# A change to a kernel

A Trainium2 kernel in raw Bass. Each change is traced through the code before it is run; then its result is given, and at the end why.

## The inputs

From the reference program:

~~~python
kernel_name = 'mk_gnn_preln_d2_gnn_r8_d6ea26'
~~~

The reference program's inputs, by name, type and shape:

~~~text
x: float32 [12500, 96]
src: int32 [400000]
dst: int32 [400000]
edge_attr_32: float32 [400000, 32]
edge_weight: float32 [400000]
L0_gnn_mW1: float32 [128, 96]
L0_gnn_mb1: float32 [96]
L0_gnn_mW2: float32 [96, 96]
L0_gnn_mb2: float32 [96]
L0_gnn_gW1: float32 [128, 96]
L0_gnn_gb1: float32 [96]
L0_gnn_gW2: float32 [96, 1]
L0_gnn_gb2: float32 [1]
L0_gnn_uW1: float32 [192, 96]
L0_gnn_ub1: float32 [96]
L0_gnn_uW2: float32 [96, 96]
L0_gnn_ub2: float32 [96]
L0_gnn_ln_g: float32 [96]
L0_gnn_ln_b: float32 [96]
L1_gnn_W0: float32 [96, 96]
L1_gnn_b0: float32 [96]
L1_gnn_W1: float32 [96, 96]
L1_gnn_b1: float32 [96]
L1_gnn_Wr0: float32 [96, 96]
L1_gnn_br0: float32 [96]
L1_gnn_Wr1: float32 [96, 96]
L1_gnn_br1: float32 [96]
~~~

## The kernel

This version passes the check below. Parts that the changes do not touch are left out, as marked.

~~~python
import contextlib
import concourse.bass as bass
import concourse.mybir as mybir
from concourse.alu_op_type import AluOpType as ALU
F32 = mybir.dt.float32
I32 = mybir.dt.int32
BF16 = mybir.dt.bfloat16
F16 = mybir.dt.float16
ACT = mybir.ActivationFunctionType
AX = mybir.AxisListType
N = 12500
E = 400000
D = 96
ED = 32
P = 128
EPS = 1e-5
TILES_PER_CHUNK = 7
CHUNK = P * TILES_PER_CHUNK
CHUNKS = -(-N // CHUNK)
NODES = CHUNKS * CHUNK
CF = TILES_PER_CHUNK * D
QUAD = 4
GROUP = 8
QUADS_PER_ITER = 4
# ... lines 25 to 31 left out
WINDOW = 64
WINDOW_LOG2 = 6
ACC = NODES + WINDOW
# ... lines 35 to 38 left out
GB = GROUPS // 4
# ... lines 40 to 48 left out
HALF = CHUNK // 2
HALVES = 2 * CHUNKS
BLOCKS = CHUNKS * TILES_PER_CHUNK
FAN = 7
# ... lines 53 to 72 stand in the diff
HALF_BLOCKS = BLOCKS // 2
# ... lines 74 to 77 left out
PIECE_BLOCKS = BLOCKS // PIECES
PIECE_Z = PIECE_BLOCKS * QUAD_FANS
HALF_PIECES = PIECES // 2
# ... lines 81 to 87 stand in the diff
ADD_PARTS = 6
ADD_PART = SIDE // ADD_PARTS
LATE_GROUPS = SIDE_TILES // GROUP
MASKED = MAIN_TILES - SIDE_TILES
PASSES = 2 * (N // WINDOW + 1)
# ... lines 93 to 103 stand in the diff
UPD_ROWS = D + 3
def after(engine, semaphore, value):
    if not (isinstance(value, int) and value <= 0):
        engine.wait_ge(semaphore, value)
# ... lines 108 to 115 left out
LN_CENTRE = 3
LN_STATS = 6
FIRST_READ = 4
FIRST_STEPS = FIRST_READ + 3
SRC_COPIES = 6
DEG_STEPS = 4
SECOND_X1 = 3
SECOND_CENTRED = SECOND_X1 + LN_CENTRE
SECOND_STEPS = SECOND_CENTRED + 2
COMB_READ = 1
COMB_STEPS = 2
def build(nc, io):
    ctx = contextlib.ExitStack()
    with ctx:
        def sb(name, shape, dt=F32):
            return ctx.enter_context(nc.sbuf_tensor(name, shape, dt))
        def ps(name, columns):
            return ctx.enter_context(nc.psum_tensor(name, [P, columns], F32))
        def sem(name):
            return ctx.enter_context(nc.semaphore(name))
        def dram(name, shape):
            return nc.dram_tensor(name, shape, F32).ap()
        def sb_in(phase, name, shape, dt=F32):
            return phase.enter_context(nc.sbuf_tensor(name, shape, dt))
        src_table = dram("src_table", [CHUNKS, P, TILES_PER_CHUNK * H2])
        conv_table = [dram(f"conv_table{l}", [CHUNKS, P, CF]) for l in range(2)]
# ... lines 142 to 152 stand in the diff
        conv_rows = [t.rearrange("c p (k f) -> (c p k) f", f=D) for t in conv_table]
        acc = sb("acc", [P, ACC])
# ... lines 155 to 172 left out
        with contextlib.ExitStack() as conv_phase:
            hot_own = [sb_in(conv_phase, f"conv_hot{b}", [P, GROUP * WINDOW]) for b in range(2)]
            feat_half = sb_in(conv_phase, "feat_half", [D, HALF])
# ... lines 176 to 182 stand in the diff
                never = sb_in(prep_phase, "never", [P, MASKED])
                prep_i = [sb_in(prep_phase, f"prep_i{i}", [P, SLICE], I32) for i in range(3)]
# ... lines 185 to 190 left out
        with contextlib.ExitStack() as node_phase:
            t_c = sb_in(node_phase, "t_c", [P, CHUNK])
            m_c = sb_in(node_phase, "m_c", [P, CF])
            buf_q = sb_in(node_phase, "buf_q", [P, CF])
            h_t = [sb_in(node_phase, f"h_t{p}", [D + 1, CHUNK]) for p in range(2)]
# ... lines 196 to 202 stand in the diff
        base_f = sb("base_f", [P, GROUPS])
# ... lines 204 to 232 left out
        conv_w = [sb(f"conv_w{l}", [D, H2]) for l in range(2)]
# ... lines 234 to 237 left out
        x_c = [sb(f"x_c{p}", [P, CF]) for p in range(2)]
        buf_h = [sb(f"buf_h{p}", [P, CHUNK]) for p in range(2)]
        buf_b = [sb(f"buf_b{p}", [P, CHUNK]) for p in range(2)]
        hid_all = sb("hid", [P, QUADS_PER_ITER * QUAD * H2])
# ... lines 242 to 245 left out
        h_c = [b[:, 0:CF] for b in buf_h]
# ... lines 247 to 250 left out
        scale_c = [b[0:D, :] for b in buf_h]
        add_c = [b[0:D, :] for b in buf_b]
        pre_c = [hid_all[0:D, CHUNK * p:CHUNK * (p + 1)] for p in range(2)]
        mix_s, dinv_c = buf_h[0][0:D, 0:HALF], buf_h[0][0:D, HALF:CHUNK]
        mix_a, mix_c = buf_b[0][0:D, 0:HALF], buf_b[0][0:D, HALF:CHUNK]
        tab_c = s_c0[:, 0:CF]
# ... lines 257 to 273 stand in the diff
        side_base = streams[0:1, 6 * STEP_TILES:6 * STEP_TILES + SIDE].bitcast(I32)
        side_out = streams[0:D, 6 * STEP_TILES + SIDE:6 * STEP_TILES + SIDE + FANS]
# ... lines 276 to 284 left out
        sg = [ps("sg0", 512), ps("sg1", 512)]
# ... lines 286 to 289 left out
        table_ps = [px[:, 0:4 * D], const[:, WINDOW + D:WINDOW + 4 * D]]
# ... lines 291 to 339 left out
        s_feat_src = [sem(f"feat_src_out{p}") for p in range(2)]
        s_feat_in = [sem(f"feat_in{p}") for p in range(2)]
        s_feat_new = [sem(f"feat_new_out{p}") for p in range(2)]
# ... lines 343 to 345 left out
        s_kept_out = [sem(f"hidden_kept{p}") for p in range(2)]
        s_passed = sem("passed")
        s_round = [sem(f"round{p}_open") for p in range(3)]
        s_acc0 = [sem(f"acc_zeroed{p}") for p in range(3)]
        s_up_in = [sem(f"upd_in{p}") for p in range(2)]
# ... lines 351 to 353 left out
        s_first = sem("upd_first_norm")
# ... lines 355 to 359 left out
        s_second = sem("upd_second_norm")
# ... lines 361 to 365 left out
        s_x1_out = sem("x1_out")
        s_dinv_out = sem("dinv_out")
        tb = [{k: sem(f"table{l}_{k}") for k in ("mm", "scaled", "out")} for l in range(2)]
        cv = [{k: sem(f"conv{l}_{k}") for k in
               ("hot", "weighted", "seg", "acc", "shift",
# ... lines 371 to 377 stand in the diff
        cb = [{k: sem(f"comb{l}_{k}") for k in ("in0", "in1", "steps", "kept")} for l in range(2)]
# ... lines 379 to 383 left out
        def tiles(ap, f=D):
            return ap.rearrange("p (k f) -> p k f", f=f)
# ... lines 386 to 389 left out
        def chunk(t, c):
            return t[bass.ds(c, 1), :, :].rearrange("o p f -> (o p) f")
# ... lines 392 to 405 left out
        def table_slot(k):
            if k < 4:
                return pb[:, 512 * (k // 2) + H2 * (k % 2):512 * (k // 2) + H2 * (k % 2 + 1)]
            return sg[(k - 4) // 2][:, H2 * (k % 2):H2 * (k % 2 + 1)]
        TABLE_SLOTS = [(pb[:, 0:2 * H2], 0, 2), (pb[:, 512:512 + 2 * H2], 2, 2),
# ... lines 411 to 416 stand in the diff
            for c in range(begin, 2):
# ... lines 418 to 423 left out
                body(c, c % 2, c // 2)
# ... lines 425 to 434 stand in the diff
            eng.wait_ge(semaphore, value)
            if not isinstance(value, int):
                eng.sem_inc(s_passed, 1)
        def load_rounds(eng):
            return eng.value_load(rounds_i[0:1, 0:1], min_val=1, max_val=N // WINDOW + 1)
        def gathered(it, unit, spared):
# ... lines 441 to 447 stand in the diff
                if round_start:
                    round_start(r)
                iteration(0, n0, True, False, None)
                with eng.Fori(0, SLICES) as c:
                    done = eng.snap(r * SLICES + c)
                    for i in range(SLICE_ITERS):
                        if parts and parts[i]:
# ... lines 455 to 462 stand in the diff
                    it = eng.snap(o + BUILD_FROM)
                    iteration(it, n0 + it, False, False, (o, eng.snap(o0 + o)))
                iteration(ITERS - 1, n0 + (ITERS - 1), False, True, (OCTETS - 1, o0 + (OCTETS - 1)))
                if round_end:
                    round_end(r)
        def load_passes(eng):
            eng.wait_ge(s_passes, 1)
# ... lines 470 to 490 stand in the diff
                                           src[:, k * D:(k + 1) * D], ident[:, :])
            return last
        @block.sync
        def _(sp):
            sp.dma_start(dst_i, io["dst"]).then_inc(s_edges, 16)
            for p in range(2):
                sp.dma_start(x_c[p][:, :], chunk(io["x"], p)).then_inc(s_x_in[p], 16)
# ... lines 498 to 502 left out
            for name, t in (("gate_w2", gate_w2), ("gate_b2", gate_b2), ("ln_g", ln_g), ("ln_b", ln_b)):
                sp.dma_start(t[:, :], io[name].partition_broadcast(P)).then_inc(s_weights, 16)
            sp.dma_start(weight[:, :], io["weight"]).then_inc(s_weights, 16)
            sp.wait_ge(s_pool_const, 1)
            for t in range(QUAD):
                sp.dma_start(w_attr[ED * t:ED * (t + 1), H2 * t:H2 * (t + 1)], io["w_attr"]).then_inc(s_weights, 16)
            sp.wait_ge(s_ready, 1)
# ... lines 510 to 516 stand in the diff
            def source(c, p, pair):
                if not is_at(c, CHUNKS - 2, CHUNKS - 1):
                    sp.wait_ge(s_src, LN_STATS * c + LN_CENTRE)
                    sp.dma_start(x_c[p][:, :], chunk(io["x"], c + 2)).then_inc(s_x_in[p], 16)
# ... lines 521 to 563 left out
            sp.sem_inc(s_prep_out, 16)
            sp.sem_inc(s_built, BUILT_CREDIT)
            sp.sem_inc(s_evac, EVAC_CREDIT)
# ... lines 567 to 591 stand in the diff
            for c in (CHUNKS - 2, CHUNKS - 1):
                store_feat(c, c % 2)
                store_table(c, 0)
            sp.wait_ge(s_dinv, CHUNKS)
# ... lines 596 to 621 stand in the diff
                    sp.dma_start(feat_half[:, :], half_chunk(feat_keep[l], h)).then_inc(s["in"], 16)
                    sp.dma_start(dinv_c, dinv_halves[bass.ds(h, 1), :].partition_broadcast(D)).then_inc(s["in"], 16)
                def store_mix_half(h, s=mx, l=l):
                    sp.dma_start(half_chunk(mix_scale[l], h), mix_s).then_inc(s["out"], 16)
                    sp.dma_start(half_chunk(mix_add[l], h), mix_a).then_inc(s["out"], 16)
                def conv_unit(u, n0, u0, h0, late, mix, more, s=cv[l], m=mx):
                    nu = u0 + u
                    if mix:
                        wait_apart(sp, m["done"], h0 + u * 2 + 1)
                        load_mix_half(u * 2)
# ... lines 632 to 638 stand in the diff
                            load_mix_half(u * 2 + 1)
                    wait_apart(sp, s["added"], nu + SIDE_CREDIT)
                    load_base(u)
                    if mix:
                        wait_apart(sp, m["done"], h0 + u * 2 + 3)
                        store_mix_half(u * 2 + 1)
                sp.sem_inc(cv[l]["seg"], SEG_CREDIT)
                sp.sem_inc(cv[l]["acc"], ACC_CREDIT)
                sp.sem_inc(cv[l]["added"], SIDE_CREDIT)
                sp.sem_inc(cv[l]["eaten"], EATEN_CREDIT)
                sp.sem_inc(cv[l]["out"], OUT_CREDIT)
# ... lines 650 to 666 stand in the diff
                        conv_unit(u, n0, u0, h0, late, True, True)
# ... lines 668 to 670 left out
                    wait_apart(sp, mx["out"], h0 * 32 + (32 * HALVES + 32))
# ... lines 672 to 682 stand in the diff
                def combine(c, p, pair, l=l):
# ... lines 684 to 707 left out
        def _(pool):
# ... lines 709 to 765 left out
            def update(c, p, pair):
# ... lines 767 to 771 left out
                pool.tensor_copy(columns(acc, c, D), zero[0:D, :].to_broadcast([D, CHUNK])).then_inc(s_acc0[1], 1)
                pool.wait_ge(s_second, SECOND_STEPS * c + SECOND_STEPS)
# ... lines 774 to 779 stand in the diff
            for l in range(2):
                pool.wait_ge(tb[l]["out"], 16 * CHUNKS)
# ... lines 782 to 803 stand in the diff
                        gather_step(k, k % 2, k // 2, n0, c0)
# ... lines 805 to 814 stand in the diff
        @block.tensor
        def _(pe):
# ... lines 817 to 821 left out
            for m, bank in ((0, pa), (1, pb)):
                for q in range(4):
                    last = nc.tensor.transpose(bank[0:GB, P * q:P * (q + 1)],
# ... lines 825 to 896 left out
            def hidden(c, p, pair):
                pe.wait_ge(s_feat_in[p], 16 * pair + 16)
                for i in range(2):
                    out = pb[0:D, 512 * i:512 * i + HALF]
                    nc.tensor.matmul(out, upd_top[:, :], feat_in[p][:, HALF * i:HALF * (i + 1)], start=True, stop=False)
                    last = nc.tensor.matmul(out, msg_upd[:, :], half_columns(acc, c, i, D + 1), start=False, stop=True)
                last.then_inc(s_up_u, 1)
            def new_h(c, p):
                pe.wait_ge(s_up_h, c + 1)
# ... lines 906 to 915 stand in the diff
                if not is_at(c, 0):
                    pe.wait_ge(s_first, FIRST_STEPS * (c - 1) + FIRST_READ)
                for k in range(TILES_PER_CHUNK):
                    last = nc.tensor.matmul(node_slot(sg, k, D + 1), node_cols(u_t, k, UPD_ROWS), upd_w2[:, :],
                                            start=True, stop=True)
                last.then_inc(s_up_mm, 1)
# ... lines 922 to 934 left out
            table_rows(CHUNKS - 1, (CHUNKS - 1) % 2, 0)
# ... lines 936 to 953 stand in the diff
                    for b in range(PIECE_BLOCKS):
# ... lines 955 to 977 left out
                with pe.Fori(0, passes) as p:
                    n0, u0 = pe.snap(p * MAIN_GROUPS), pe.snap(p * UNITS)
                    c0 = conv_pass(p, l, passes)
# ... lines 981 to 987 stand in the diff
                    with pe.Fori(MIX_UNITS // 2, UNITS // 2) as v:
                        conv_pair(v, n0, u0, h0, r0, False)
                def combine(c, p, pair, l=l):
# ... lines 991 to 993 left out
                    else:
                        pe.wait_ge(cb[1]["steps"], COMB_STEPS * c + COMB_STEPS)
                        after(pe, s_final, 2 * (c - 1))
                        for k in range(TILES_PER_CHUNK):
                            last = nc.tensor.transpose(node_slot(out_ps[p], k), node_cols(h_t[p], k, D), ident[0:D, 0:D])
# ... lines 999 to 1001 left out
        def _(act):
# ... lines 1003 to 1093 left out
            def prepared(c, done):
                act.wait_ge(s_prep, done * ALL_PREP + sum(PREP_STEPS))
# ... lines 1096 to 1102 stand in the diff
                for i in range(2):
# ... lines 1104 to 1123 left out
            for l in range(2):
# ... lines 1125 to 1142 left out
                def conv_unit(u, w, u0, h0, mix, more, s=cv[l]):
# ... lines 1144 to 1152 left out
                    act.wait_ge(s["added"], nu + SIDE_CREDIT)
                    nc.scalar.activation(side_out, side_ps[w], ACT.Copy,
                                         scale=side_flag[0:D, 0:1]).then_inc(s["out"], 1)
                def conv_pair(v, u0, h0, mix, more=True):
# ... lines 1157 to 1163 stand in the diff
                        conv_pair(v, u0, h0, True)
# ... lines 1165 to 1176 left out
        def _(dve):
# ... lines 1178 to 1416 left out
            def side_places(c, done):
# ... lines 1418 to 1432 left out
                do.wait()
# ... lines 1434 to 1440 stand in the diff
            do.did(v.tensor_scalar(side_diag, ident[:, :], side_all[:, 0:1], None, ALU.mult))
# ... lines 1442 to 1459 left out
            dve.wait_ge(s_rel_out, 32)
# ... lines 1461 to 1471 stand in the diff
                do = Steps(dve, s_first, FIRST_STEPS * c)
# ... lines 1473 to 1475 left out
                dve.wait_ge(s_up_in[p], 32 * pair + 32)
# ... lines 1477 to 1503 left out
            def second_norm(c, p):
# ... lines 1505 to 1520 left out
                assert do.n == SECOND_STEPS
# ... lines 1522 to 1536 stand in the diff
                if l == 0:
# ... lines 1538 to 1544 stand in the diff
                                    ALU.is_equal).then_inc(s["hot"], 1)
                    dve.wait_ge(s["hot"], n + 1)
# ... lines 1547 to 1563 stand in the diff
                    if t0 == 0:
# ... lines 1565 to 1578 left out
                def mix(h, hn, s=mx, l=l):
# ... lines 1580 to 1596 left out
                    v.tensor_tensor(mix_a, mix_a, own, ALU.add).then_inc(s["done"], 1)
                def conv_unit(u, n0, u0, h0, c0, late, with_sides, with_mix, more):
                    nu = dve.snap(u0 + u)
# ... lines 1600 to 1612 stand in the diff
                            mix(h, h0 + h)
                with dve.Fori(0, passes) as p:
                    late = dve.value_load(late_i[0:1, bass.ds(p, 1)], min_val=0, max_val=1)
                    place_windows(Steps(dve, cv[l]["shift"], p * 4), iota_now[:, :], pass_shift[:, bass.ds(p, 1)],
                                  pass_f[:, bass.ds(p, 1)])
                    n0, u0 = dve.snap(p * MAIN_GROUPS), dve.snap(p * UNITS)
                    h0 = dve.snap(conv_pass(p, l, passes) * HALVES)
# ... lines 1620 to 1628 stand in the diff
                        conv_unit(u, n0, u0, h0, c0, late, True, True, True)
# ... lines 1630 to 1636 stand in the diff
                def final(c, p, pair):
# ... lines 1638 to 1644 left out
                def combine(c, p, pair, s=cb[l], l=l):
# ... lines 1646 to 1652 left out
                    if l == 0:
# ... lines 1654 to 1660 stand in the diff
                        if not is_at(c, 0):
                            final(c - 1, 1 - p, pair - (1 - p))
                    assert do.n == COMB_STEPS
                if l == 0:
# ... lines 1665 to 1671 stand in the diff
def kernel(x, src, dst, edge_attr_32, edge_weight, **w):
# ... lines 1673 to 1713 left out
    in_map, io = {}, {}
# ... lines 1715 to 1717 left out
        io[name] = nc.dram_tensor("in_" + name, a.shape, mybir.dt.from_np(a.dtype), kind="ExternalInput").ap()
# ... lines 1719 to 1722 left out
~~~

## The check

Each version is built for the chip and then run in the instruction-level simulator with its race detector on. The run must end, and the outputs must be finite and agree with the reference within bounds. A version can fail by a data race, a semaphore race, a deadlock, NaN or inf, wrong values, a read of memory that it has not written, or a refusal by the build. The simulator fills memory that was never written with NaN and refuses most reads of bytes that still belong to an earlier tile.

## Change 1, to the kernel above

~~~diff
--- before.py
+++ after.py
@@ -53,20 +53,21 @@
 OCTET = 8
 UNIT_QUADS = 18
 SIDE = QUAD * UNIT_QUADS
-UNITS = 18
+UNITS = 20
 SIDE_TILES = SIDE * UNITS
 SIDE_QUADS = SIDE_TILES // QUAD
 OCTETS = SIDE_TILES // OCTET
 MAIN_TILES = TILES - SIDE_TILES
-STEP_GROUPS = 3
-STEP_TILES = STEP_GROUPS * GROUP
+STEP_SIZE = (2, 3)
+PAIR_GROUPS = sum(STEP_SIZE)
+STEP_TILES = max(STEP_SIZE) * GROUP
 UNIT_STEPS = 4
-UNIT_GROUPS = UNIT_STEPS * STEP_GROUPS
+UNIT_GROUPS = UNIT_STEPS // 2 * PAIR_GROUPS
 MAIN_GROUPS = MAIN_TILES // GROUP
 LEAD_GROUPS = MAIN_GROUPS - UNITS * UNIT_GROUPS
-LEAD_STEPS = -(-LEAD_GROUPS // STEP_GROUPS)
-LEAD_SKIP = LEAD_STEPS * STEP_GROUPS - LEAD_GROUPS
+LEAD_STEPS = 5
 STEPS = LEAD_STEPS + UNIT_STEPS * UNITS
+UNIT_SLOTS = [(k, slot) for k in range(LEAD_STEPS, LEAD_STEPS + UNIT_STEPS) for slot in range(STEP_SIZE[k % 2])]
 STEPS_OF = [(STEPS + 1) // 2, STEPS // 2]
 FANS = SIDE * FAN
 QUAD_FANS = QUAD * FAN
@@ -81,7 +82,7 @@
 RING = 4
 RING_TURNS = 2 * PIECES // RING
 MIX_UNITS = HALVES // 2
-MIX_AFTER = (2, 8)
+MIX_AFTER = (2, 6)
 MIX_STEPS_AT = (1, 3)
 TANH_AFTER = (6, 12)
 SEGMENT_AFTER = tuple(-(-(m + 1) * PIECES // UNIT_GROUPS) - 1 for m in range(UNIT_GROUPS))
@@ -93,11 +94,11 @@
 NEVER = 1.0e6
 ROUNDER = 12582912.0
 CONV_SPARED = [min(GROUP - 1, max(0, PAD_TILES - GROUP * b)) for b in range(LEAD_GROUPS)]
-SEG_CREDIT, ACC_CREDIT, SIDE_CREDIT = 2 * STEP_GROUPS, STEP_GROUPS, 1
+SEG_CREDIT, ACC_CREDIT, SIDE_CREDIT = PAIR_GROUPS, PAIR_GROUPS, 1
 BUILT_CREDIT, EVAC_CREDIT, EATEN_CREDIT, OUT_CREDIT = SLOTS, 1, RING, 2
-SLICES = 6
+SLICES = 5
 SLICE = SIDE_TILES // SLICES
-SLICE_ITERS = 4
+SLICE_ITERS = 3
 BUILD_FROM = ITERS - OCTETS
 PREP_STEPS = (18, 6, 8)
 ALL_PREP = sum(PREP_STEPS)
@@ -142,11 +143,11 @@
         h_src = dram("h_src", [CHUNKS, P, CF])
         x1_keep = dram("x1_keep", [CHUNKS, P, CF])
         dinv_rows = dram("dinv_rows", [CHUNKS, P, TILES_PER_CHUNK])
-        mix_scale = [dram(f"mix_scale{l}", [HALVES, D, HALF]) for l in range(2)]
-        mix_add = [dram(f"mix_add{l}", [HALVES, D, HALF]) for l in range(2)]
-        feat_src = dram("feat_src", [HALVES, D, HALF])
+        mix_scale = [dram(f"mix_scale{l}", [D, NODES]) for l in range(2)]
+        mix_add = [dram(f"mix_add{l}", [D, NODES]) for l in range(2)]
+        feat_src = dram("feat_src", [D, NODES])
         adjacency = [dram(f"adjacency{i}", [HALF_PIECES, P, SIDE_QUADS, PIECE_Z]) for i in range(2)]
-        feat_keep = [dram(f"feat_keep{l}", [HALVES, D, HALF]) for l in range(2)]
+        feat_keep = [dram(f"feat_keep{l}", [D, NODES]) for l in range(2)]
         rel_keep = dram("rel_keep", [P, 2 * MAIN_TILES])
         dinv_halves = dinv_rows.rearrange("c (h p) k -> (c h) (p k)", h=2)
         src_rows = src_table.rearrange("c p (k f) -> (c p k) f", f=H2)
@@ -176,7 +177,6 @@
         work_end = sb("work_end", [P, 1752])
         with contextlib.ExitStack() as conv_phase:
             ring = [sb_in(conv_phase, f"ring{i}", [P, UNIT_QUADS, PIECE_Z]) for i in range(RING)]
-            rows_more = sb_in(conv_phase, "rows_more", [P, GROUP * D])
         with contextlib.ExitStack() as edges_phase:
             side_res = sb_in(edges_phase, "side_res", [P, 5, SIDE_TILES])
             with contextlib.ExitStack() as prep_phase:
@@ -196,7 +196,7 @@
             feat_c = [sb_in(node_phase, f"feat_c{p}", [D, CHUNK]) for p in range(2)]
             setup_edges = sb_in(node_phase, "setup_edges", [P, TILES + 2 * GROUPS])
         node_end = sb("node_end", [P, max(5 * SIDE_TILES + 2 * BLOCKS * QUAD_FANS + SLOTS * (2 * P + Z_PAD),
-                                          RING * UNIT_QUADS * PIECE_Z + GROUP * D)])
+                                          RING * UNIT_QUADS * PIECE_Z)])
         feat_space = [sb(f"feat_in{p}", [P, CHUNK]) for p in range(2)]
         feat_in = [t[0:D, :] for t in feat_space]
         side_now = sb("side_now", [P, 5, OCTET])
@@ -257,17 +257,17 @@
         src_ids = [sb(f"src_ids{b}", [P, GROUP], I32) for b in range(GROUPS_PER_ITER)]
         hid = [hid_all[:, QUAD * H2 * s:QUAD * H2 * (s + 1)].rearrange("p (t f) -> p t f", f=H2)
                for s in range(QUADS_PER_ITER)]
-        logit = [sb(f"logit{b}", [P, QUAD]) for b in range(2)]
-        gate_t = [sb(f"gate_t{b}", [P, QUAD]) for b in range(2)]
+        logit = [b[:, CF:CF + QUAD] for b in buf_h]
+        gate_t = [b[:, CF + QUAD:CF + 2 * QUAD] for b in buf_h]
         count_i = hid_all[:, QUAD * H2 * 3:QUAD * H2 * 3 + 2 * Z_PAD].bitcast(I32)
-        rows_own = [hid_all[:, GROUP * D * b:GROUP * D * (b + 1)] for b in range(STEP_GROUPS)]
-        rows_of = [[feat_space[0][:, 0:GROUP * D], rows_own[0], rows_own[1]],
-                   [feat_space[1][:, 0:GROUP * D], rows_own[2], rows_more[:, :]]]
-        hots_of = [[hot_own[0][:, :], x_c[0][:, 0:GROUP * WINDOW], x_c[1][:, 0:GROUP * WINDOW]],
+        rows_own = [hid_all[:, GROUP * D * b:GROUP * D * (b + 1)] for b in range(3)]
+        rows_of = [[feat_space[0][:, 0:GROUP * D], rows_own[0]],
+                   [feat_space[1][:, 0:GROUP * D], rows_own[1], rows_own[2]]]
+        hots_of = [[hot_own[0][:, :], x_c[0][:, 0:GROUP * WINDOW]],
                    [hot_own[1][:, :], buf_h[1][:, 0:GROUP * WINDOW], buf_b[1][:, 0:GROUP * WINDOW]]]
         conv_g = [[t.rearrange("p (t f) -> p t f", f=D) for t in step] for step in rows_of]
         conv_s = [[t.rearrange("p (t w) -> p t w", w=WINDOW) for t in step] for step in hots_of]
-        streams = hid_all[:, STEP_GROUPS * GROUP * D:]
+        streams = hid_all[:, 3 * GROUP * D:]
         conv_ids = [streams[:, STEP_TILES * j:STEP_TILES * (j + 1)].bitcast(I32) for j in range(2)]
         conv_rel = [streams[:, STEP_TILES * j:STEP_TILES * (j + 1)] for j in range(2, 4)]
         conv_wt = [streams[:, STEP_TILES * j:STEP_TILES * (j + 1)] for j in range(4, 6)]
@@ -371,7 +371,7 @@
                 "base", "eaten", "out", "added")} for l in range(2)]
         s_conv_ids = [sem(f"conv_ids{j}_in") for j in range(2)]
         s_conv_edges = [sem(f"conv_edges{j}_in") for j in range(2)]
-        s_rows = [[sem(f"conv_rows{j}{slot}") for slot in range(STEP_GROUPS)] for j in range(2)]
+        s_rows = [[sem(f"conv_rows{j}{slot}") for slot in range(STEP_SIZE[j])] for j in range(2)]
         s_chain = sem("side_chain")
         s_ring = [sem(f"ring{i}_in") for i in range(RING)]
         mx = {k: sem(f"mix_{k}") for k in ("in", "gate", "tanh", "steps", "done", "out")}
@@ -411,6 +411,8 @@
                        (sg[0][:, 0:2 * H2], 4, 2), (sg[1][:, 0:H2], 6, 1)]
         out_ps = [sg, table_ps]
         NODE_SLOTS = [(0, 4), (4, 3)]
+        def rows_ps(l, p):
+            return sg if l == 1 and p == 1 else table_ps
         def node_slot(banks, k, f=D):
             return banks[k // 4][:, f * (k % 4):f * (k % 4 + 1)]
         def over_chunks(eng, body, begin=0):
@@ -425,10 +427,14 @@
         def is_at(c, *chunks):
             return isinstance(c, int) and c in chunks
         def load_feat(queue, c, p):
-            queue.dma_start(in_halves(feat_in[p]), whole_chunk(feat_src, c)).then_inc(s_feat_in[p], 16)
+            queue.dma_start(feat_in[p], whole_chunk(feat_src, c)).then_inc(s_feat_in[p], 16)
+        def load_hidden(queue, c, p):
+            queue.dma_start(h_c[p], chunk(h_src, c)).then_inc(s_up_in[p], 16)
+        def load_nodes(queue, c, p):
+            queue.dma_start(x_c[p][:, :], chunk(io["x"], c)).then_inc(s_up_in[p], 16)
         def load_update(queue, c, p):
-            queue.dma_start(h_c[p], chunk(h_src, c)).then_inc(s_up_in[p], 16)
-            queue.dma_start(x_c[p][:, :], chunk(io["x"], c)).then_inc(s_up_in[p], 16)
+            load_hidden(queue, c, p)
+            load_nodes(queue, c, p)
         def load_x1(queue, c, p):
             queue.dma_start(x_c[p][:, :], chunk(x1_keep, c)).then_inc(s_x1_in[p], 16)
         def wait_apart(eng, semaphore, value):
@@ -441,7 +447,7 @@
             return it * (16 * unit) + 16 * (unit - spared)
         def gathers_back(pool, semaphores, counts, s_round):
             pool.inc_swdge_sem(semaphores, counts, mode="sub").then_inc(s_round, 1)
-        def edge_pass(eng, rounds, iteration, round_end=None, parts=None, round_start=None, alone=0):
+        def edge_pass(eng, rounds, iteration, round_end=None, parts=None, round_start=None, alone=0, ends=None):
             with eng.Fori(0, rounds) as r:
                 n0 = eng.snap(r * ITERS)
                 o0 = eng.snap(r * OCTETS)
@@ -455,8 +461,8 @@
                             parts[i](c, done)
                         it = eng.snap(c * SLICE_ITERS + (1 + i))
                         iteration(it, n0 + it, False, False, None)
-                with eng.Fori(1 + SLICES * SLICE_ITERS, BUILD_FROM) as it:
-                    iteration(it, n0 + it, False, False, None)
+                        if ends and ends[i]:
+                            ends[i](c, done)
                 for o in range(alone):
                     iteration(BUILD_FROM + o, n0 + (BUILD_FROM + o), False, False, (o, o0 + o))
                 with eng.Fori(alone, OCTETS - 1) as o:
@@ -470,21 +476,16 @@
             return eng.value_load(passes_i[0:1, 0:1], min_val=1, max_val=PASSES)
         def conv_pass(p, l, passes):
             return p if l == 0 else passes + p
-        def group_of(k, slot):
-            return k * STEP_GROUPS - LEAD_SKIP + slot
-        def slots_of(k):
-            return range(LEAD_SKIP if isinstance(k, int) and k == 0 else 0, STEP_GROUPS)
+        def group_of(k, slot, u=0):
+            return u * UNIT_GROUPS + (k // 2 * PAIR_GROUPS + k % 2 * STEP_SIZE[0] + slot)
         def rows_gathered(m, j, slot):
-            first = group_of(j, slot)
-            return m * (16 * GROUP) + (16 * (GROUP - CONV_SPARED[first]) if first >= 0 else 0)
+            return m * (16 * GROUP) + 16 * (GROUP - CONV_SPARED[group_of(j, slot)])
         def table_chunk(c, k=0, m=TILES_PER_CHUNK):
             return table_sb[:, bass.ds(c * CF + D * k, D * m)]
         def half_chunk(t, h):
-            return t[bass.ds(h, 1), :, :].rearrange("o d n -> (o d) n")
+            return t[:, bass.ds(h * HALF, HALF)]
         def whole_chunk(t, c):
-            return t[bass.ds(c * 2, 2), :, :].rearrange("h d n -> d h n")
-        def in_halves(ap):
-            return ap.rearrange("d (h n) -> d h n", h=2)
+            return t[:, bass.ds(c * CHUNK, CHUNK)]
         def transposes(src):
             for k in range(TILES_PER_CHUNK):
                 last = nc.tensor.transpose(pa[0:D, 512 * (k // 4) + P * (k % 4):512 * (k // 4) + P * (k % 4 + 1)],
@@ -510,7 +511,7 @@
             rounds = load_rounds(sp)
             def table(c, p):
                 sp.wait_ge(s_src_ht, 4 * c + 4)
-                sp.dma_start(whole_chunk(feat_src, c), in_halves(feat_c[p][:, :])).then_inc(s_feat_src[p], 16)
+                sp.dma_start(whole_chunk(feat_src, c), feat_c[p][:, :]).then_inc(s_feat_src[p], 16)
                 sp.wait_ge(s_src_ev, SRC_COPIES * c + SRC_COPIES)
                 sp.dma_start(chunk(src_table, c), s_c[p][:, :]).then_inc(s_table_out[p], 16)
                 sp.dma_start(chunk(h_src, c), hc_c[p]).then_inc(s_h_out[p], 16)
@@ -567,25 +568,29 @@
             for h in range(2):
                 sp.sem_inc(s_block_out[h], 32)
             edge_pass(sp, rounds, edges, edges_end, round_start=edges_start, alone=2,
-                      parts=(load_side_edges, None, None, keep_side_rel))
+                      parts=(load_side_edges, None, None), ends=(None, None, keep_side_rel))
             def store_table(c, l):
                 sp.wait_ge(tb[l]["scaled"], 2 * c + 2)
                 sp.dma_start(chunk(conv_table[l], c), table_chunk(c)).then_inc(tb[l]["out"], 16)
             def store_feat(c, p):
                 sp.wait_ge(s_up_ht, 4 * c + 4)
-                sp.dma_start(whole_chunk(feat_keep[0], c), in_halves(feat_c[p][:, :])).then_inc(s_feat_new[p], 16)
+                sp.dma_start(whole_chunk(feat_keep[0], c), feat_c[p][:, :]).then_inc(s_feat_new[p], 16)
             def update(c, p, pair):
-                sp.wait_ge(s_second, SECOND_STEPS * c + SECOND_X1)
-                sp.dma_start(chunk(x1_keep, c), x_c[p][:, :]).then_inc(s_x1_out, 16)
-                if not is_at(c, CHUNKS - 2, CHUNKS - 1):
-                    sp.wait_ge(s_second, SECOND_STEPS * c + SECOND_CENTRED)
-                    sp.wait_ge(s_x1_out, 16 * c + 16)
-                    load_update(sp, c + 2, p)
+                further = not is_at(c, CHUNKS - 2, CHUNKS - 1)
+                if further:
                     sp.wait_ge(s_up_u, c + 1)
                     load_feat(sp, c + 2, p)
+                    sp.wait_ge(s_first, FIRST_STEPS * c + FIRST_READ)
+                    load_hidden(sp, c + 2, p)
                 if not is_at(c, 0, 1):
                     store_feat(c - 2, p)
                     store_table(c - 2, 0)
+                sp.wait_ge(s_second, SECOND_STEPS * c + SECOND_X1)
+                sp.dma_start(chunk(x1_keep, c), x_c[p][:, :]).then_inc(s_x1_out, 16)
+                if further:
+                    sp.wait_ge(s_second, SECOND_STEPS * c + SECOND_CENTRED)
+                    sp.wait_ge(s_x1_out, 16 * c + 16)
+                    load_nodes(sp, c + 2, p)
             for p in range(2):
                 sp.wait_ge(s_h_out[p], 16 * (CHUNKS // 2))
             over_chunks(sp, update)
@@ -596,26 +601,23 @@
             sp.dma_start(dinv_rows.rearrange("c p k -> p c k"),
                          dinv[:, :].rearrange("p (c k) -> p c k", k=TILES_PER_CHUNK)).then_inc(s_dinv_out, 16)
             passes = load_passes(sp)
-            sp.wait_ge(s_dinv_out, 16)
-            for p in range(2):
-                sp.wait_ge(s_feat_new[p], 16 * (CHUNKS // 2))
             for l in range(2):
-                def load_ids(j, k, late, skip=0):
-                    sp.dma_start(conv_ids[j][:, GROUP * skip:].rearrange("p (g t) -> p g t", t=GROUP),
-                                 io["src"][bass.ds(late * LATE_GROUPS + group_of(k, skip), STEP_GROUPS - skip), :, :
+                def load_ids(j, k, late, u=0):
+                    sp.dma_start(conv_ids[j][:, 0:GROUP * STEP_SIZE[j]].rearrange("p (g t) -> p g t", t=GROUP),
+                                 io["src"][bass.ds(late * LATE_GROUPS + group_of(k, 0, u), STEP_SIZE[j]), :, :
                                            ].rearrange("g p t -> p g t")).then_inc(s_conv_ids[j], 16)
-                def load_edges(j, k, late, skip=0):
-                    tile0, width = GROUP * group_of(k, skip), GROUP * (STEP_GROUPS - skip)
-                    sp.dma_start(conv_rel[j][:, GROUP * skip:],
+                def load_edges(j, k, late, u=0):
+                    tile0, width = GROUP * group_of(k, 0, u), GROUP * STEP_SIZE[j]
+                    sp.dma_start(conv_rel[j][:, 0:width],
                                  rel_keep[:, bass.ds(late * MAIN_TILES + tile0, width)]).then_inc(s_conv_edges[j], 16)
-                    sp.dma_start(conv_wt[j][:, GROUP * skip:],
+                    sp.dma_start(conv_wt[j][:, 0:width],
                                  io["weight"][:, bass.ds(late * SIDE_TILES + tile0, width)]).then_inc(s_conv_edges[j], 16)
-                def load_step_after(j, m, k, n0, late, s=cv[l]):
-                    for slot in slots_of(k):
+                def load_step_after(j, m, k, n0, late, u=0, s=cv[l]):
+                    for slot in range(STEP_SIZE[j]):
                         wait_apart(sp, s_rows[j][slot], rows_gathered(m, j, slot))
-                    load_ids(j, k + 2, late)
-                    wait_apart(sp, s["weighted"], n0 + group_of(k, STEP_GROUPS))
-                    load_edges(j, k + 2, late)
+                    load_ids(j, k + 2, late, u)
+                    wait_apart(sp, s["weighted"], n0 + group_of(k, STEP_SIZE[j], u))
+                    load_edges(j, k + 2, late, u)
                 def load_base(u, s=cv[l]):
                     sp.dma_start(side_base, io["dst"][0:1, bass.ds(MAIN_TILES + u * SIDE, SIDE)]).then_inc(s["base"], 16)
                 def load_mix_half(h, s=mx, l=l):
@@ -632,7 +634,7 @@
                     for k in range(UNIT_STEPS):
                         if more or k < UNIT_STEPS - 2:
                             step = k + LEAD_STEPS
-                            load_step_after(step % 2, u * 2 + step // 2, u * UNIT_STEPS + step, n0, late)
+                            load_step_after(step % 2, u * 2 + step // 2, step, n0, late, u)
                         if mix and k == 1:
                             wait_apart(sp, m["done"], h0 + u * 2 + 2)
                             store_mix_half(u * 2)
@@ -650,17 +652,17 @@
                 if l == 0:
                     sp.sem_inc(mx["done"], 1)
                     sp.sem_inc(mx["out"], 32)
-                if l == 1:
-                    for p in range(2):
-                        sp.wait_ge(s_kept_out[p], 16 * (CHUNKS // 2))
                 with sp.Fori(0, passes) as p:
                     wait_apart(sp, s_round[l + 1], p + 1)
                     late = sp.value_load(late_i[0:1, bass.ds(p, 1)], min_val=0, max_val=1)
                     n0, u0 = sp.snap(p * MAIN_GROUPS), sp.snap(p * UNITS)
                     h0 = sp.snap(conv_pass(p, l, passes) * HALVES)
                     for k in range(2):
-                        load_ids(k, k, late, LEAD_SKIP if k == 0 else 0)
-                        load_edges(k, k, late, LEAD_SKIP if k == 0 else 0)
+                        load_ids(k, k, late)
+                        load_edges(k, k, late)
+                    sp.wait_ge(s_dinv_out, 16)
+                    for q in range(2):
+                        sp.wait_ge((s_feat_new, s_kept_out)[l][q], 16 * (CHUNKS // 2))
                     for k in range(LEAD_STEPS):
                         load_step_after(k % 2, k // 2, k, n0, late)
                     with sp.Fori(0, MIX_UNITS) as u:
@@ -672,11 +674,11 @@
                 wait_apart(sp, cv[l]["eaten"], passes * (UNITS * PIECES) + EATEN_CREDIT)
                 wait_apart(sp, cv[l]["seg"], passes * MAIN_GROUPS + SEG_CREDIT)
                 def load_mix(c, p, s=cb[l], l=l):
-                    sp.dma_start(in_halves(scale_c[p]), whole_chunk(mix_scale[l], c)).then_inc(s[f"in{p}"], 16)
-                    sp.dma_start(in_halves(add_c[p]), whole_chunk(mix_add[l], c)).then_inc(s[f"in{p}"], 16)
+                    sp.dma_start(scale_c[p], whole_chunk(mix_scale[l], c)).then_inc(s[f"in{p}"], 16)
+                    sp.dma_start(add_c[p], whole_chunk(mix_add[l], c)).then_inc(s[f"in{p}"], 16)
                 def store_kept(c, p):
                     sp.wait_ge(cb[0]["kept"], c + 1)
-                    sp.dma_start(whole_chunk(feat_keep[1], c), in_halves(h_t[p][0:D, :])).then_inc(s_kept_out[p], 16)
+                    sp.dma_start(whole_chunk(feat_keep[1], c), h_t[p][0:D, :]).then_inc(s_kept_out[p], 16)
                 def store_out(c):
                     sp.wait_ge(s_final, 2 * c + 2)
                     sp.dma_start(chunk(io["out"], c), tab_c).then_inc(s_out, 16)
@@ -774,6 +776,7 @@
                 inverse_root(11, 1).then_inc(s_second_pow, 1)
                 if not is_at(c, CHUNKS - 1):
                     x_plus_b(c + 1, 1 - p, pair + p)
+            pool.sem_inc(s_round[1], 1)
             x_plus_b(0, 0, 0)
             over_chunks(pool, update)
             passes = load_passes(pool)
@@ -782,22 +785,21 @@
                 if l == 1:
                     pool.wait_ge(cb[0]["kept"], CHUNKS)
                 def gather_group(n, j, slot, spared, s=cv[l], l=l):
-                    wait_apart(pool, s["seg"], n + (SEG_CREDIT - 2 * STEP_GROUPS + 1))
+                    wait_apart(pool, s["seg"], n + (SEG_CREDIT - PAIR_GROUPS + 1))
                     for t in range(spared, GROUP):
                         col = GROUP * slot + t
                         pool.indirect_dma_start(
                             out=conv_g[j][slot][:, t, :], out_offset=None, in_=conv_rows[l],
                             in_offset=bass.IndirectOffsetOnAxis(ap=conv_ids[j][:, col:col + 1], axis=0),
                         ).then_inc(s_rows[j][slot], 16)
-                def gather_step(k, j, m, n0, c0):
+                def gather_step(k, j, m, n0, c0, u=0):
                     wait_apart(pool, s_conv_ids[j], c0 * (16 * STEPS_OF[j]) + m * 16 + 16)
-                    for slot in slots_of(k):
-                        g = group_of(k, slot)
+                    for slot in range(STEP_SIZE[j]):
+                        g = group_of(k, slot, u)
                         gather_group(n0 + g, j, slot, CONV_SPARED[g] if isinstance(g, int) else 0)
                 def conv_unit(u, n0, c0):
                     for k in range(LEAD_STEPS, LEAD_STEPS + UNIT_STEPS):
-                        gather_step(u * UNIT_STEPS + k, k % 2, u * 2 + k // 2, n0, c0)
-                pool.sem_inc(s_round[l + 1], 1)
+                        gather_step(k, k % 2, u * 2 + k // 2, n0, c0, u)
                 with pool.Fori(0, passes) as p:
                     n0, c0 = pool.snap(p * MAIN_GROUPS), pool.snap(conv_pass(p, l, passes))
                     for k in range(LEAD_STEPS):
@@ -805,10 +807,12 @@
                     with pool.Fori(0, UNITS) as u:
                         conv_unit(u, n0, c0)
                     wait_apart(pool, cv[l]["acc"], n0 + (MAIN_GROUPS + ACC_CREDIT))
-                    every = [(j, slot) for j in range(2) for slot in range(STEP_GROUPS)]
+                    every = [(j, slot) for j in range(2) for slot in range(STEP_SIZE[j])]
                     gathers_back(pool, [s_rows[j][slot] for j, slot in every],
                                  [rows_gathered(STEPS_OF[j] - 1, j, slot) for j, slot in every], s_round[l + 1])
                 if l == 0:
+                    wait_apart(pool, s_round[1], passes + 1)
+                    pool.sem_inc(s_round[2], 1)
                     with pool.Fori(0, CHUNKS) as c:
                         pool.wait_ge(cb[0]["steps"], COMB_STEPS * c + COMB_READ)
                         pool.tensor_copy(columns(acc, c, D), zero[0:D, :].to_broadcast([D, CHUNK])).then_inc(s_acc0[2], 1)
@@ -906,10 +910,10 @@
                 after(pe, s_up_ht, 4 * c)
                 transposes(q_c[p]).then_inc(s_up_t, 1)
             def table_rows(c, p, l):
-                after(pe, tb[l]["scaled"], 2 * c)
+                after(pe, tb[l]["scaled"], 2 * (c - l))
                 for k in range(TILES_PER_CHUNK):
                     nodes = tile_cols(h_t[p], k, D) if l == 0 else node_cols(h_t[p], k, D)
-                    last = nc.tensor.matmul(node_slot(table_ps, k), nodes, conv_w[l][:, 0:D], start=True, stop=True)
+                    last = nc.tensor.matmul(node_slot(rows_ps(l, p), k), nodes, conv_w[l][:, 0:D], start=True, stop=True)
                 last.then_inc(tb[l]["mm"], 1)
             def update(c, p, pair):
                 pe.wait_ge(s_up_g, 3 * c + 3)
@@ -936,18 +940,18 @@
             passes = load_passes(pe)
             for l in range(2):
                 pe.wait_ge(tb[l]["scaled"], 2 * CHUNKS)
-                def segment(k, j, m, slot, n0, s=cv[l]):
-                    if slot == 0 and not (isinstance(k, int) and k < 2):
-                        pe.wait_ge(s["acc"], n0 + group_of(k - 1, ACC_CREDIT))
+                def segment(k, j, m, slot, n0, u=0, s=cv[l]):
+                    if slot == 0 and k >= 2:
+                        pe.wait_ge(s["acc"], n0 + group_of(k - 1, ACC_CREDIT, u))
                     pe.wait_ge(s_rows[j][slot], rows_gathered(m, j, slot))
-                    pe.wait_ge(s["weighted"], n0 + group_of(k, slot + 1))
+                    pe.wait_ge(s["weighted"], n0 + group_of(k, slot + 1, u))
                     for t in range(GROUP):
                         op = nc.tensor.matmul(sg[j][0:D, WINDOW * slot:WINDOW * (slot + 1)], conv_g[j][slot][:, t, :],
                                               conv_s[j][slot][:, t, :], start=(t == 0), stop=(t == GROUP - 1))
                     op.then_inc(s["seg"], 1)
                 def unit_segment(i, u, n0):
-                    k, slot = LEAD_STEPS + i // STEP_GROUPS, i % STEP_GROUPS
-                    segment(u * UNIT_STEPS + k, k % 2, u * 2 + k // 2, slot, n0)
+                    k, slot = UNIT_SLOTS[i]
+                    segment(k, k % 2, u * 2 + k // 2, slot, n0, u)
                 def piece(w, i, loaded, s=cv[l]):
                     turn, slot = divmod(PIECES * w + i, RING)
                     pe.wait_ge(s_ring[slot], loaded * (16 * RING_TURNS) + (16 * turn + 16))
@@ -981,7 +985,7 @@
                     h0, r0 = pe.snap(c0 * HALVES), pe.snap(c0 * (UNITS // 2))
                     wait_apart(pe, s_round[l + 1], p + 1)
                     for k in range(LEAD_STEPS):
-                        for slot in slots_of(k):
+                        for slot in range(STEP_SIZE[k % 2]):
                             segment(k, k % 2, k // 2, slot, n0)
                     with pe.Fori(0, MIX_UNITS // 2) as v:
                         conv_pair(v, n0, u0, h0, r0, True)
@@ -1096,7 +1100,7 @@
                 act.wait_ge(s_prep_out, done * 16 + 32)
             act.wait_ge(s_rel_out, 32)
             edge_pass(act, rounds, edges, lambda r: act.wait_ge(s_acc, r * GROUPS + GROUPS),
-                      parts=(None, None, None, prepared))
+                      parts=(None, None, prepared))
             def hidden(c):
                 act.wait_ge(s_up_u, c + 1)
                 after(act, s_up_mm, c)
@@ -1157,7 +1161,11 @@
                     for w in range(2):
                         conv_unit(act.snap(v * 2 + w), w, u0, h0, mix, more or w == 0)
                 with act.Fori(0, passes) as p:
-                    u0, h0 = act.snap(p * UNITS), act.snap(conv_pass(p, l, passes) * HALVES)
+                    cp = act.snap(conv_pass(p, l, passes))
+                    u0, h0 = act.snap(p * UNITS), act.snap(cp * HALVES)
+                    for j in range(2):
+                        wait_apart(act, s_conv_ids[j], cp * (16 * STEPS_OF[j]) + 16)
+                        wait_apart(act, s_conv_edges[j], cp * (32 * STEPS_OF[j]) + 32)
                     for i in range(RING):
                         load_piece(0, i, 0, u0)
                     with act.Fori(0, MIX_UNITS // 2) as v:
@@ -1434,7 +1442,7 @@
                 do.did(v.tensor_scalar(side_part(4, c), k_b, -1.0, None, ALU.add))
                 assert do.n == PREP_STEPS[2]
             edge_pass(dve, rounds, edges, round_start=edges_start,
-                      parts=(side_sources, side_blocks, side_places, None))
+                      parts=(side_sources, side_blocks, side_places))
             do = Steps(dve, s_all, 0)
             do.did(v.tensor_reduce(side_all[:, 0:1], side_ok[:, :], AX.X, ALU.min))
             do.wait()
@@ -1461,11 +1469,11 @@
             dve.wait_ge(s_prep_out, rounds * (16 * SLICES) + 16)
             def dinv_of(c, k=0, m=TILES_PER_CHUNK):
                 return dinv[:, bass.ds(c * TILES_PER_CHUNK + k, m)]
-            def scale_table(c, l):
+            def scale_table(c, p, l):
                 dve.wait_ge(tb[l]["mm"], c + 1)
                 dve.wait_ge(s_dinv, c + 1)
-                for bank, (k, m) in zip(table_ps, NODE_SLOTS):
-                    v.tensor_tensor(tiles(table_chunk(c, k, m)), tiles(bank),
+                for bank, (k, m) in zip(rows_ps(l, p), NODE_SLOTS):
+                    v.tensor_tensor(tiles(table_chunk(c, k, m)), tiles(bank[:, 0:D * m]),
                                     dinv_of(c, k, m).unsqueeze(2).to_broadcast([P, m, D]),
                                     ALU.mult).then_inc(tb[l]["scaled"], 1)
             def first_norm(c, p, pair):
@@ -1522,15 +1530,15 @@
             def update(c, p, pair):
                 first_norm(c, p, pair)
                 if not is_at(c, 0, 1):
-                    scale_table(c - 2, 0)
+                    scale_table(c - 2, p, 0)
                 if not is_at(c, 0):
                     new_h(c - 1, 1 - p)
                 degrees(c)
                 second_norm(c, p)
             over_chunks(dve, update)
-            scale_table(CHUNKS - 2, 0)
+            scale_table(CHUNKS - 2, CHUNKS % 2, 0)
             new_h(CHUNKS - 1, (CHUNKS - 1) % 2)
-            scale_table(CHUNKS - 1, 0)
+            scale_table(CHUNKS - 1, (CHUNKS - 1) % 2, 0)
             passes = load_passes(dve)
             for l in range(2):
                 dve.wait_ge(s_acc0[l + 1], CHUNKS)
@@ -1538,7 +1546,7 @@
                     dve.wait_ge(s_x1_out, 16 * CHUNKS)
                     dve.wait_ge(s_up_t, CHUNKS)
                 def spread_group(n, j, slot, s=cv[l]):
-                    dve.wait_ge(s["seg"], n + (SEG_CREDIT - 2 * STEP_GROUPS + 1))
+                    dve.wait_ge(s["seg"], n + (SEG_CREDIT - PAIR_GROUPS + 1))
                     cols = slice(GROUP * slot, GROUP * (slot + 1))
                     v.tensor_tensor(conv_s[j][slot], iota_now[:, :].unsqueeze(1).to_broadcast([P, GROUP, WINDOW]),
                                     conv_rel[j][:, cols].unsqueeze(2).to_broadcast([P, GROUP, WINDOW]),
@@ -1547,17 +1555,17 @@
                     v.tensor_tensor(conv_s[j][slot], conv_s[j][slot],
                                     conv_wt[j][:, cols].unsqueeze(2).to_broadcast([P, GROUP, WINDOW]),
                                     ALU.mult).then_inc(s["weighted"], 1)
-                def spread_step(k, j, m, slot, n0, c0):
-                    if slot == slots_of(k)[0]:
+                def spread_step(k, j, m, slot, n0, c0, u=0):
+                    if slot == 0:
                         dve.wait_ge(s_conv_edges[j], c0 * (32 * STEPS_OF[j]) + m * 32 + 32)
-                    spread_group(n0 + group_of(k, slot), j, slot)
-                def add_group(k, j, slot, n0, late, chained, s=cv[l]):
-                    g = group_of(k, slot)
+                    spread_group(n0 + group_of(k, slot, u), j, slot)
+                def add_group(k, j, slot, n0, late, chained, u=0, s=cv[l]):
+                    g = group_of(k, slot, u)
                     start = dve.value_load(base_i[0:1, bass.ds(late * LATE_GROUPS + g, 1)], min_val=0, max_val=NODES)
                     window = acc[0:D, bass.ds(start, WINDOW)]
                     dve.wait_ge(s["acc"], n0 + g + ACC_CREDIT)
                     after(dve, s_chain, chained)
-                    dve.wait_ge(s["seg"], n0 + group_of(k, STEP_GROUPS) + SEG_CREDIT)
+                    dve.wait_ge(s["seg"], n0 + group_of(k, STEP_SIZE[j], u) + SEG_CREDIT)
                     v.tensor_tensor(window, window, sg[j][0:D, WINDOW * slot:WINDOW * (slot + 1)],
                                     ALU.add).then_inc(s["acc"], 1)
                 def add_side(t0, t1, nu, groups, s=cv[l]):
@@ -1600,13 +1608,13 @@
                     done = 0
                     for at in range(UNIT_STEPS):
                         k = LEAD_STEPS + at
-                        for slot in range(STEP_GROUPS):
+                        for slot in range(STEP_SIZE[(k - 1) % 2]):
                             if more or at < UNIT_STEPS - 1:
-                                spread_step(u * UNIT_STEPS + (k + 1), (k + 1) % 2, u * 2 + (k + 1) // 2, slot, n0, c0)
-                            add_group(u * UNIT_STEPS + (k - 1), (k - 1) % 2, slot, n0, late, done)
+                                spread_step(k + 1, (k + 1) % 2, u * 2 + (k + 1) // 2, slot, n0, c0, u)
+                            add_group(k - 1, (k - 1) % 2, slot, n0, late, done, u)
                             if with_sides and slot > 0 and done < SIDE:
                                 add_side(done, done + ADD_PART, nu - 1,
-                                         n0 + group_of(u * UNIT_STEPS + (k - 1), slot + 1))
+                                         n0 + group_of(k - 1, slot + 1, u))
                                 done += ADD_PART
                         if with_mix and at in MIX_STEPS_AT:
                             h = u * 2 + MIX_STEPS_AT.index(at)
@@ -1620,9 +1628,9 @@
                     c0 = dve.snap(conv_pass(p, l, passes))
                     wait_apart(dve, s_round[l + 1], p + 1)
                     for k in range(-1, LEAD_STEPS):
-                        for slot in slots_of(k + 1):
+                        for slot in range(STEP_SIZE[(k + 1) % 2]):
                             spread_step(k + 1, (k + 1) % 2, (k + 1) // 2, slot, n0, c0)
-                        for slot in slots_of(k - 1) if k > 0 else ():
+                        for slot in range(STEP_SIZE[(k - 1) % 2] if k > 0 else 0):
                             add_group(k - 1, (k - 1) % 2, slot, n0, late, 0)
                     conv_unit(0, n0, u0, h0, c0, late, False, True, True)
                     with dve.Fori(1, MIX_UNITS) as u:
@@ -1630,7 +1638,7 @@
                     with dve.Fori(MIX_UNITS, UNITS - 1) as u:
                         conv_unit(u, n0, u0, h0, c0, late, True, False, True)
                     conv_unit(UNITS - 1, n0, u0, h0, c0, late, True, False, False)
-                    for slot in range(STEP_GROUPS):
+                    for slot in range(STEP_SIZE[(STEPS - 1) % 2]):
                         add_group(STEPS - 1, (STEPS - 1) % 2, slot, n0, late, SIDE)
                     for t in range(0, SIDE, ADD_PART):
                         add_side(t, t + ADD_PART, u0 + (UNITS - 1), n0 + MAIN_GROUPS)
@@ -1654,7 +1662,7 @@
                         after(dve, s["kept"], c - 1)
                         do.did(v.tensor_tensor(pre_c[p], t, add_c[p], ALU.add))
                         if not is_at(c, 0):
-                            scale_table(c - 1, 1)
+                            scale_table(c - 1, 1 - p, 1)
                     else:
                         after(dve, s_out_t, c - 1)
                         do.did(v.tensor_tensor(h, t, add_c[p], ALU.add))
@@ -1665,7 +1673,7 @@
                     dve.wait_ge(tb[0]["out"], 16 * CHUNKS)
                 over_chunks(dve, combine)
                 if l == 0:
-                    scale_table(CHUNKS - 1, 1)
+                    scale_table(CHUNKS - 1, (CHUNKS - 1) % 2, 1)
                     dve.wait_ge(cb[0]["kept"], CHUNKS)
                 else:
                     final(CHUNKS - 1, (CHUNKS - 1) % 2, (CHUNKS - 1) // 2)
~~~

### Trace

1. The diff, hunk by hunk.
- Constants: UNITS 18→20, steps of 2 and 3 groups alternating, LEAD_STEPS 5, UNIT_SLOTS, MIX_AFTER (2, 6).
- Credits become 5 and 5; SLICES 5, SLICE_ITERS 3.
- DRAM `mix_*` and `feat_*` become [D, NODES].
- `rows_more` goes; `node_end`, `logit`, `gate_t`, `rows_of`, `hots_of`, `streams` and `s_rows` are remapped.
- `rows_ps` adds the sg banks for layer 1 odd chunks.
- Update loads are split and reordered. `edge_pass` gains `ends` and loses a middle loop.
- `group_of` takes u; `rows_gathered`, `half_chunk` and `whole_chunk` are rewritten.
- SP, Pool, PE, ACT and DVE conv loops follow; the `s_round` credit and the `s_feat_new` and `s_kept_out` waits move, and ACT gains waits on ids and edges.

2. Counts. The left-out lines set TILES. With 3125 real tiles padded to a whole number of 16-tile iterations, TILES = 3136 and ITERS = 196. SIDE = 72, SIDE_TILES = 1440, OCTETS = 180, MAIN_TILES = 1696, MAIN_GROUPS = 212. UNIT_GROUPS = 2·5 = 10, so LEAD_GROUPS = 12. Five lead steps hold 2+3+2+3+2 = 12. STEPS = 85 and STEPS_OF = [43, 42], giving 86+126 = 212. All agree.

3. Does the edge pass still cover each iteration once? Iteration 0, then 5·3 = 15 iterations (1 to 15), and BUILD_FROM = 196−180 = 16. The removed loop would be empty. On SP octets 0 and 1 run alone, 2 to 178 loop, and iteration 195 is last. SLICE = 288 and 5·288 = 1440. Covered.

4. Group indices. `group_of(5,0)` = 2·5+2 = 12, the first after the lead. `group_of(9,0,u)` = 10u+22, which equals `group_of(5,0,u+1)`. In unit 19, k=8 gives 190+20 = 210 and 211. The tail adds step 84, parity 0, two slots: 210 and 211. UNIT_SLOTS has 3+2+3+2 = 10 entries, matching UNIT_GROUPS.

5. Buffer reuse. `gather_group` waits seg ≥ n+1 with credit 5, so n−4 segments are done and group n−5 is finished. Group 5 is step 2 slot 0 and reuses group 0's rows; group 7 (step 3 slot 0) reuses group 2's. Exact. PE waits acc ≥ `group_of(k-1, 5)`; with credit 5 that means every step up to k−2 has been added, which frees sg[k%2]. The DVE add waits seg for its whole step, so no matmul of that bank is open. Between passes `gathers_back` follows acc = n0+212+5. Closed.

6. Side adds. Slots above 0 over steps 4 to 7 number 1+2+1+2 = 6, and 6·12 = 72 = SIDE. All side windows are added.

7. Gather semaphores. CONV_SPARED begins 7, 3, 0 with 11 pad tiles. `rows_gathered(0,0,0)` = 16 and (0,0,1) = 80. Pool issues one and five gathers. These match; later trips add 128 each.

8. Which memory do the spared tiles expose? Group 0 now sits in slot 0, `feat_space[0][:, 0:GROUP * D]`, where it used to sit in slot 1, `rows_own[0]`, inside `hid_all`. PE multiplies all eight tiles, `conv_g[j][slot][:, t, :]`, over 128 partitions, while only t=7 has been gathered. `feat_in` writes partitions 0 to 95 only. Partitions 96 to 127, columns 0 to 671, need an earlier writer, such as an edge-phase use of the full tile. Zero weights do not remove NaN. Any such writer is in left-out lines; the printed ones show none. This stays open and is serious.

9. PSUM. `rows_ps(1, 1)` is sg. PE waits scaled ≥ 2(c−1), so chunk c−2, the last user of the same parity, has been read. DVE calls `scale_table(c - 1, 1 - p, 1)`, the same parity; chunk 13 uses parity 1. The read `bank[:, 0:D * m]` is 384 or 288 columns, inside the bank. Layer 0 keeps 2c and `table_ps`. Writer and reader are in different banks when they overlap. The next conv starts after `tb[l]["scaled"]` reaches 28.

10. Moved round credit. `s_round[1]` opens early, yet SP reaches its conv loads only after the update loop and `s_dinv`. These loads fill columns from 2304 of `hid_all`; streams use 144+72+504 = 720, up to 3024 of 3072 if H2 is 192. `pre_c` ends at 1792, so early ids for layer 1 do not meet it. Pool gathers still wait `tb[l]["out"]` and, for layer 1, `kept`. DVE spreading still waits `s_acc0` and `s_x1_out`.

11. Ring against `feat_c`. The rings share the node-phase space. The SP wait on `s_feat_new` used to precede `sp.sem_inc(cv[l]["eaten"], EATEN_CREDIT)` and now follows it, so that path from the feature store to ACT's ring loads is gone for layer 0. For layer 1 the old credit already came before the `s_kept_out` wait, while `h_t` overlaps the ring too, so ACT's left-out lines must hold an ordering of their own there. Whether they hold the layer 0 twin is not printed. The SP reads of `feat_keep` and `dinv_rows` in the mix loads do come after the moved waits.

12. New ACT waits. `s_conv_ids` ≥ cp·16·STEPS_OF+16 and edges with 32 are met by SP's first loads of the pass, which need only `s_round`. No cycle. The later load on each stream is issued after its consumer waited on the first, so the full count keeps its meaning.

13. Slice end. SP stores the side rel at the end of iteration i=2, while ACT's `prepared`, before its own i=2, waits `s_prep_out` ≥ 16·done+32. ACT therefore needs SP's iteration to finish first. If SP's `edges(it)` waited for ACT's iteration `it`, this would hang; if it only prefetches behind `it-1`, it runs. The body is left out.

14. Update reorder. `load_hidden` writes `h_c` after FIRST_READ of chunk c, so `h_c` must have no later reader; the norm body is left out. SP's wait for `scale_table(c-2)` is met after `first_norm(c)`, whose loads were issued in update c−2. No cycle. `s_up_in` still needs both transfers, 32 per pair.

15. Layout and aliases. All readers and writers of `feat_src`, `feat_keep` and `mix_*` use the new slices; half h is columns 448h, and a chunk is two halves. `logit` and `gate_t` take columns 672 to 679 of `buf_h`, clear of `h_c`; `dinv_c` and `scale_c` come in later phases. `rows_more` gives up 768 floats and `side_res` takes 720 more; a total cannot be formed.

16. Weighing. All printed arithmetic, credits and bank reuse close. Open are the upper partitions of `feat_space[0]` (NaN), the ring against the feature store (a race), and ACT's slice wait (a hang), each resting on left-out lines. The riskiest new access is PE's read of the spared tiles in `feat_space[0]`; no printed line closes it, so the pass would need an earlier writer of the upper partitions. With every visible relation consistent, a pass is the slightly likelier forecast.

Verdict before the run: it passes the check (chance of passing: 54 in 100).

### Result

The version read memory that it had not written, or went out of bounds.

~~~text
RuntimeError: Attempt to read data for sbuf tensor feat_in0 (id: 72) accessed memory that's partially uninitialized
~~~

## Trying a fix

Step 8 found it: tensor `feat_in0` is `feat_space[0]`, now group 0's rows. Group 1 has `CONV_SPARED` 3, so swapping slots would not suffice. Both parity-0 buffers must have been written in full: `rows_own[0]` and `rows_own[1]` held these groups before; fully gathered parity 1 can take both `feat_space` tiles.

~~~diff
--- before.py
+++ after.py
@@ -262,6 +262,6 @@
         count_i = hid_all[:, QUAD * H2 * 3:QUAD * H2 * 3 + 2 * Z_PAD].bitcast(I32)
         rows_own = [hid_all[:, GROUP * D * b:GROUP * D * (b + 1)] for b in range(3)]
-        rows_of = [[feat_space[0][:, 0:GROUP * D], rows_own[0]],
-                   [feat_space[1][:, 0:GROUP * D], rows_own[1], rows_own[2]]]
+        rows_of = [[rows_own[0], rows_own[1]],
+                   [feat_space[0][:, 0:GROUP * D], feat_space[1][:, 0:GROUP * D], rows_own[2]]]
         hots_of = [[hot_own[0][:, :], x_c[0][:, 0:GROUP * WINDOW]],
                    [hot_own[1][:, :], buf_h[1][:, 0:GROUP * WINDOW], buf_b[1][:, 0:GROUP * WINDOW]]]
~~~

Groups 0 and 1 return to the bytes that the passing kernel used for them. Groups 2, 3 and 4 have `CONV_SPARED` 0, so every tile in both `feat_space` buffers is gathered before PE reads it. Shapes, semaphores and the space total stay the same. The remaining risk is a fault hidden behind this one, above all the ring against the feature store, whose ACT lines are left out. Chance of passing: 79 in 100.

The patched version passed the check.

The run confirms the cure: PE's spared tiles are now read from written bytes, with no order added and the steps of 2 and 3 groups kept. "must have been written in full" asks too much: earlier writes are needed only under tiles 0 to 6 of group 0 and 0 to 2 of group 1. The lines that write these columns of `hid_all` before the first conv pass are left out; that they are written rests on the kernel before the change, which passed with groups 0 and 1 in the same bytes, and on this run. The swap of slots alone was not run, and the patched version was not run on a chip.

## Why change 1 failed

The check decides the case: no read of bytes that nothing has written. Before the change `LEAD_SKIP`, then 1, left slot 0 of step 0 empty, so the partly gathered groups fell into slots 1 and 2, inside `hid_all`, and a full gather of step 2 came first in the remaining buffer. The failing version was not run on a chip; leftover NaN bits there would survive a zero weight.

The trace in hindsight. Step 8 reached the exact place, then left the matter open for a possible "edge-phase use of the full tile", and step 16 turned that into a pass because the other arithmetic agreed. That writer was assumed.

The printed code pointed the other way. `feat_in = [t[0:D, :] for t in feat_space]` is the view that the update load writes, and the old `LEAD_SKIP` kept the partly gathered groups away from `feat_space`. A placement lost by renumbering the slots deserved more weight than agreeing counts.

Steps 11 and 13 held open a race on the ring and a hang at the slice end. The patched version keeps both sets of lines unchanged and passes, so the run met neither. The counts of steps 2 and 7 stand.

To carry over. When a change renumbers steps or slots in a kernel whose first groups are only partly gathered, check which buffer each such group now lands in, and that all partitions and columns its matmuls read are written before those reads, by the gathers or by earlier code.
